# A change to a kernel

A Trainium2 kernel in raw Bass. Each change is traced through the code before it is run; then its result is given, and at the end why.

## The inputs

From the reference program:

~~~python
kernel_name = 'mk_sandwich_d2_jaxref_r8_6d8de4'
~~~

The reference program's inputs, by name, type and shape:

~~~text
L0_attn_x: float32 [8, 512, 128]
L0_attn_W_dt: float32 [128, 128]
L0_attn_b_dt: float32 [128]
L0_attn_W_B: float32 [8, 128]
L0_attn_W_C: float32 [8, 128]
L0_attn_A_log: float32 [128, 8]
L0_attn_D_param: float32 [128]
L0_ffn_wqkv: float32 [2, 128, 1536]
L0_ffn_q_scale: float32 [2, 64]
L0_ffn_k_scale: float32 [2, 64]
L0_ffn_wo: float32 [2, 512, 128]
L0_ffn_ln_g: float32 [2, 128]
L0_ffn_ln_b: float32 [2, 128]
L0_ffn_w1: float32 [2, 128, 682]
L0_ffn_b1: float32 [2, 682]
L0_ffn_w2: float32 [2, 341, 128]
L0_ffn_b2: float32 [2, 128]
L1_attn_W_in: float32 [644, 128]
L1_attn_conv_w: float32 [384, 4]
L1_attn_conv_b: float32 [384]
L1_attn_dt_bias: float32 [4]
L1_attn_A_log: float32 [4]
L1_attn_D: float32 [4]
L1_attn_norm_w: float32 [256]
L1_attn_W_out: float32 [128, 256]
L1_ffn_centroids: float32 [8, 128]
L1_ffn_ln_g: float32 [8, 128]
L1_ffn_ln_b: float32 [8, 128]
L1_ffn_w1: float32 [8, 128, 512]
L1_ffn_b1: float32 [8, 512]
L1_ffn_w2: float32 [8, 512, 128]
L1_ffn_b2: float32 [8, 128]
~~~

## The kernel

This version passes the check below. Parts that the changes do not touch are left out, as marked.

~~~python
import concourse.bass as bass
from concourse import mybir
from collections import namedtuple
from contextlib import ExitStack
F32 = mybir.dt.float32
BF16 = mybir.dt.bfloat16
ALU = mybir.AluOpType
ACT = mybir.ActivationFunctionType
AX = mybir.AxisListType
P = 128
BATCH, SEQ, D = 8, 512, 128
TILES = SEQ // P
EPS = 1e-5
# ... lines 14 to 22 left out
def lead(eng, sem, n):
    for _ in range(n):
        eng.nop().then_inc(sem, 1)
def step(eng, ins, sem, count):
    ins.then_inc(sem, 1)
    eng.wait_ge(sem, count)
class Order:
    def __init__(self, eng, sem, per=0, base=0):
        self.eng, self.sem, self.per, self.base, self.turn, self.n = eng, sem, per, base, 0, 0
    def start(self, turn):
        self.turn, self.n = turn, 0
# ... lines 34 to 38 left out
def spread(ap, axis, n):
    ap = ap.unsqueeze(axis)
    return ap.to_broadcast([n if k == axis else m for k, m in enumerate(ap.shape)])
NT = BATCH * TILES
# ... lines 43 to 72 left out
def normalize(nc, tag, con, y, x, xn):
    GROUPS = 4
    G = NT // GROUPS
    with ExitStack() as ctx:
        sb = lambda n, s: ctx.enter_context(nc.sbuf_tensor(f"{tag}_{n}", s, F32))
        S = semaphores(nc, ctx, tag, "stats0 stats1 own0 own1 veps0 veps1 rstd0 rstd1 offset out added")
# ... lines 79 to 86 left out
        def _(dve):
            def add(g):
# ... lines 89 to 140 left out
def stage0_project(nc, xn_tok, w, con, xnT, dt, dtx):
    with ExitStack() as ctx:
        sb = lambda n, s: ctx.enter_context(nc.sbuf_tensor(n, s, F32))
        S = semaphores(nc, ctx, "p0", "staged0 staged1 xt xT xT_part proj u absu ex ln sp th pad dt dtx")
# ... lines 145 to 178 left out
        def _(act):
# ... lines 180 to 193 left out
            with act.Fori(0, GROUPS // 2) as i:
                for q in range(2):
                    act.wait_ge(S.proj, 2 * i + (q + 1))
                    act.activation(u[:, bass.ds((2 * i + q) * GW, GW)], ps_p[:, q, 0:GW], ACT.Identity,
                                   bias=w["b_dt"]).then_inc(S.u, 1)
# ... lines 199 to 213 left out
def is_at(k, chunk):
    return isinstance(k, int) and k == chunk
def stage0_scan(nc, w, con, xnT, dt, dtx, y):
    with ExitStack() as ctx:
        sb = lambda n, s: ctx.enter_context(nc.sbuf_tensor(n, s, F32))
        pb = lambda n, s: ctx.enter_context(nc.psum_tensor(n, s, F32))
        S = semaphores(nc, ctx, "s0", "arg tanh dA B C dBx sq ones ss root h hC Y out own zero")
        W, ROWS, N = N_STATE * CW, N_STATE * BATCH, N_STATE
# ... lines 222 to 227 left out
        first = sb("s0_first", [P, ROWS])
        sq = sb("s0_sq", [P, ROWS])
        ss, root, scale = sb("s0_ss", [P, BATCH]), sb("s0_root", [P, BATCH]), sb("s0_scale", [P, BATCH])
        psB, psC = pb("s0_psB", [P, 2, 512]), pb("s0_psC", [P, 2, 512])
# ... lines 232 to 245 left out
            def turn(g, q):
                for c in range(GC):
                    k = g * GC + c
                    pool.wait_ge(S.ss, k + 1)
                    pool.tensor_tensor(root[:, :], ss[:, :], con["half"][:, 0:BATCH], ALU.pow).then_inc(S.root, 1)
                    if not is_last(g):
                        decay_argument(k + GC, c)
# ... lines 253 to 268 left out
            def turn(g, q):
                if not is_last(g):
                    for c in range(GC):
                        decay(g * GC + (GC + c), 1 - q, c)
                if not is_at(g, 0):
                    copy_out(g - 1, 1 - q)
# ... lines 275 to 290 left out
            def turn(g, q):
                for c in range(GC):
                    pe.wait_ge(S.sq, g * GC + (c + 1))
                    pe.matmul(psS[:, 0:ROWS], con["ones"], sq[:, :], start=True, stop=True).then_inc(S.ones, 1)
                    for n in range(c * PER, (c + 1) * PER):
                        if not is_at(g, 0):
                            rows_of(psC, w["WC_rep"], g - 1, n, S.hC, S.C)
                        if not is_last(g):
                            rows_of(psB, w["WB_rep"], g + 1, n, S.dBx, S.B)
                    if not is_at(g, 0):
                        for n in range((c - 1) * PER, c * PER):
                            if n >= 0:
                                sum_state(g - 1, 1 - q, n)
                if not is_at(g, 0):
                    for n in range(N - PER, N):
                        sum_state(g - 1, 1 - q, n)
# ... lines 307 to 328 left out
            def turn(g, q):
                dve.wait_ge(S.dBx, g * N + (N + 2))
                if not is_at(g, 0):
                    dve.wait_ge(S.hC, g * N - (N - 2))
                for c in range(GC):
                    k = g * GC + c
                    dA_k, dBx_k = dA[:, q, c, :], dBx[:, q, c, :]
                    before = h[:, q, c - 1, :] if c else h[:, 1 - q, GC - 1, :]
                    own.start(k)
                    dve.wait_ge(S.dA, k + 3)
                    own(dve.tensor_tensor(first[:, :], step_of(dA_k, 0), step_of(before, STEPS - 1), ALU.mult))
                    own(dve.tensor_tensor(first[:, :], first[:, :], step_of(dBx_k, 0), ALU.add))
                    step(dve, dve.tensor_tensor(sq[:, :], first[:, :], first[:, :], ALU.mult), S.sq, k + 1)
                    own(dve.memset(step_of(dA_k, 0), 0.0))
                    dve.wait_ge(S.ones, k + 1)
                    step(dve, dve.tensor_reduce(ss[:, :], psS[:, 0:ROWS].rearrange("p (n b) -> p b n", b=BATCH), AX.X,
                                                ALU.add), S.ss, k + 1)
                    for n in range(c * PER, (c + 1) * PER):
                        if not is_at(g, 0):
                            outputs(g - 1, 1 - q, n)
                        if not is_last(g):
                            inputs(g + 1, 1 - q, n)
                    dve.wait_ge(S.root, k + 1)
                    own(dve.tensor_scalar(scale[:, :], root[:, :], 1e-8, None, ALU.add))
                    own(dve.reciprocal(scale[:, :], scale[:, :]))
                    own(dve.tensor_scalar(scale[:, :], scale[:, :], 20.0, 1.0, ALU.mult, ALU.min))
                    own(dve.tensor_tensor(step_of(dBx_k, 0).rearrange("p (n b) -> p n b", b=BATCH),
                                          first[:, :].rearrange("p (n b) -> p n b", b=BATCH),
                                          spread(scale[:, :], 1, N), ALU.mult))
                    step(dve, dve.tensor_tensor_scan(h[:, q, c, :], dA_k, dBx_k, 0.0, ALU.mult, ALU.add),
                         S.h, k + (2 * GC + 1))
                    own.end()
# ... lines 361 to 369 left out
def stage0_output(nc, y, con, y_tok):
    with ExitStack() as ctx:
        S = semaphores(nc, ctx, "o0", "staged0 staged1 yt y_tok")
# ... lines 373 to 386 left out
        def _(act):
            lead(act, S.y_tok, 2)
            with act.Fori(0, BATCH // 2) as i:
                for q in range(2):
                    act.wait_ge(S.yt, 2 * i + (q + 3))
                    act.copy(y_tok[:, bass.ds((2 * i + q) * TILES, TILES), :],
                             ps[:, q, :].rearrange("p (j d) -> p j d", j=TILES)).then_inc(S.y_tok, 1)
def stage0(nc, xn_tok, y_tok, con, weights):
    with ExitStack() as ctx:
# ... lines 396 to 403 left out
        S = semaphores(nc, ctx, "w0", "load th ex own")
        with nc.Block() as block:
# ... lines 406 to 409 left out
            def _(act):
                act.wait_ge(S.load, 16)
                step(act, act.activation(A16[:, :], alog, ACT.Tanh, scale=0.5 / (5.0 + 1e-8)), S.th, 1)
                act.activation(A16[:, :], A16[:, :], ACT.Exp, scale=10.0).then_inc(S.ex, 1)
            @block.vector
            def _(dve):
                dve.wait_ge(S.load, 16)
                dve.tensor_copy(WBr[:, :, :], spread(wb, 2, P)).then_inc(S.own, 1)
                dve.tensor_copy(WCr[:, :, :], spread(wc, 2, P)).then_inc(S.own, 1)
                dve.tensor_scalar(diagD[:, :], con["ident"], dpar, None, ALU.mult).then_inc(S.own, 1)
                dve.wait_ge(S.ex, 1)
# ... lines 421 to 428 left out
PAIRS = HEADS // 2
HIDDEN = int(D * 4 * 2 / 3)
KH = -(-HIDDEN // P)
W1C = 2 * KH * P
UPC = W1C + 2 * KH + 2
MASKED = -1e30
TINY = 1e-30
LN_EXP_SET = 6
# ... lines 437 to 448 left out
    S = semaphores(nc, ctx, "w1", "load prep tab")
# ... lines 450 to 474 left out
    return dict(S=S, wqk=wqk, wv=wv, wo=wo, w2=w2, b2=b2, up=up, base=base, gain=gain, tab=tab, mask_f=mask_f, mask=mask,
                ident16=ident16, tiny=tiny, pair=pair, pair_ones=pair_ones, hT=hT, ft=ft, v_skew=v_skew, loads=len(loads))
def stage1(nc, z, con, w):
    S, hT, ft, v_skew, tiny, pair, pair_ones = (w[k] for k in ("S", "hT", "ft", "v_skew", "tiny", "pair", "pair_ones"))
    with nc.Block() as block:
        @block.vector
        def _(dve):
# ... lines 482 to 492 left out
            dve.tensor_copy(w["ident16"][:, :], con["ident"]).then_inc(S.prep, 1)
# ... lines 494 to 501 left out
def stage1_layer(nc, tag, z, con, w):
    with ExitStack() as ctx:
        sb = lambda n, s, t=F32: ctx.enter_context(nc.sbuf_tensor(f"{tag}_{n}", s, t))
        pb = lambda n, s: ctx.enter_context(nc.psum_tensor(f"{tag}_{n}", s, F32))
        S = semaphores(nc, ctx, tag, "own zb zT hT hT_half free0 free1 proj vps sq ss ln rn rotC rotS sum tn v "
# ... lines 507 to 512 left out
        rc, rs = sb("rc", [P, 2, SEQ]), sb("rs", [P, 2, SEQ])
# ... lines 514 to 529 left out
        sim, mx, ex, rin, pn, pt, PT = ((S.sim0, S.sim1), (S.max0, S.max1), (S.exp0, S.exp1), (S.rin0, S.rin1),
                                        (S.pn0, S.pn1), (S.pt0, S.pt1), (S.PT0, S.PT1))
        is_first, is_last = (lambda n: is_at(n, 0)), (lambda n: is_at(n, BATCH - 1))
        rows = lambda t, s: t[:, bass.ds(s * TILES, TILES), :]
        @block.sync
        def _(sp):
            sp.dma_start(zb[:, :, :], rows(z, 0)).then_inc(S.zb, 16)
            def turn(n):
                if not is_last(n):
                    ahead = (n + 1) * TILES if isinstance(n, int) else sp.snap((n + 1) * TILES, min_val=0, max_val=NT - TILES)
                    sp.wait_ge(S.zT, n + 1)
                    sp.dma_start(zb[:, :, :], z[:, bass.ds(ahead, TILES), :]).then_inc(S.zb, 16)
                if not is_first(n):
                    shift_tokens(n - 1)
                for hp in range(PAIRS):
                    if not (is_last(n) and hp == PAIRS - 1):
                        skew_v(n * PAIRS + (hp + 1), (hp + 1) % 2)
            def shift_tokens(s):
# ... lines 548 to 550 left out
                sp.dma_start(ft[:, :, 0:h], z[:, bass.ds(tile, TILES), 0:h]).then_inc(S.shift, 16)
                sp.dma_start(ft[1:P, :, h:D], z[0:P - 1, bass.ds(tile, TILES), h:D]).then_inc(S.shift, 16)
                sp.dma_start(ft[0:1, 1:TILES, h:D], z[P - 1:P, bass.ds(tile, TILES - 1), h:D]).then_inc(S.shift, 16)
# ... lines 554 to 561 left out
        def _(pe):
# ... lines 563 to 573 left out
            def transpose_z(n):
                if is_at(n, 0):
                    pe.wait_ge(S.zb, 16)
                else:
                    pe.wait_ge(S.ln, 8 * n + 1)
# ... lines 579 to 591 left out
            def sum_squares(k, c):
                pe.wait_ge(S.sq, 2 * k + (c + 1))
                pe.wait_ge(S.ln, 2 * k + (c + 1))
# ... lines 595 to 601 left out
            def scores(k, h):
                pe.wait_ge(ex[h], k + 1)
# ... lines 604 to 660 left out
            def body(n, hp):
# ... lines 662 to 664 left out
                ahead = not (is_last(n) and hp == PAIRS - 1)
# ... lines 666 to 696 left out
            def turn(n):
                for hp in range(PAIRS):
                    body(n, hp)
# ... lines 700 to 714 left out
        def _(act):
            def load_functions():
                act.add_instruction(mybir.InstLoadActFuncSet(name=nc.get_next_instruction_name(), act_func_set_id=LN_EXP_SET,
                                                             engine=mybir.EngineType.Activation, ins=[], outs=[]))
# ... lines 719 to 721 left out
            def inverse_norm(k, c):
                act.wait_ge(S.ss, 2 * k + (c + 1))
                r, n = (rq[:, :], 2 * TILES) if c == 0 else (rk[:, :], SEQ)
                act.activation(r, psN[:, 0:n], ACT.Ln, bias=w["tiny"][:, :]).then_inc(S.ln, 1)
                act.wait_ge(S.ln, 2 * k + (c + 2))
                act.activation(r, r, ACT.Exp, scale=-0.5).then_inc(S.rn, 1)
            def exponentials(k, h):
                act.wait_ge(mx[h], k + 1)
                for j in range(TILES):
                    last = act.activation(prob[:, h, j, :], psS[:, h, j * P:(j + 1) * P], ACT.Exp,
                                          bias=nmax[:, h, j:j + 1], scale=rqc[:, j, h:h + 1], accum_out=rsum[:, h, j:j + 1])
                last.then_inc(ex[h], 1)
            def copy_probabilities(k, h):
                act.wait_ge(pt[h], k + 1)
                act.copy(probT[:, h, :], psT[:, :]).then_inc(PT[h], 1)
            def copy_z(n):
                act.wait_ge(S.zT, n + 1)
                act.copy(hT[0:64, 0:SEQ], psN[0:64, :]).then_inc(S.hT_half, 1)
                act.copy(hT[64:128, 1:1 + SEQ], psN[64:128, :]).then_inc(S.hT, 1)
            def gate_chunk(n, u, s, c):
# ... lines 742 to 744 left out
                act.activation(gl[:, c, :], psX[:, slot(n, u)[0], 1, :], ACT.Identity,
                               bias=up[:, W1C + KH + c:W1C + KH + c + 1]).then_inc(S.gate, 1)
# ... lines 747 to 750 left out
            def scale_normed(n, u, s):
                sl = slot(n, u)[0]
                act.wait_ge(S.fnt, s + 1)
                act.activation(fnT[:, :], psX[:, sl, 0, :], ACT.Identity, bias=up[:, UPC - 1:UPC],
                               scale=up[:, UPC - 2:UPC - 1]).then_inc(S.fnT, 1)
                act.wait_ge(S.fnT, s + 1)
                act.nop().then_inc(free[sl], 1)
            def body(n, hp):
                k = n * PAIRS + hp
                u, extra = FIRST_USE[hp], (1, 0, 1, 0)[hp]
                ahead = not (is_last(n) and hp == PAIRS - 1)
# ... lines 762 to 787 left out
                act.copy(oT[:, hp, :], psT[:, :]).then_inc(S.oT, 1)
                if hp == 1 and ffn:
                    scale_normed(n, u + 3, n - 1)
            def turn(n):
                for hp in range(PAIRS):
                    body(n, hp)
# ... lines 794 to 810 left out
        def _(pool):
            def add_rotated(k, c):
# ... lines 813 to 816 left out
                pool.tensor_tensor((qkT if c == 0 else rc)[:, c, :], rc[:, c, :], rs[:, c, :], ALU.add).then_inc(S.sum, 1)
# ... lines 818 to 821 left out
            def turn(n):
                for hp in range(PAIRS):
                    k = n * PAIRS + hp
                    ahead = not (is_last(n) and hp == PAIRS - 1)
                    if ahead:
                        add_rotated(k + 1, 0)
                    scale_probabilities(k, 0)
                    if ahead:
                        add_rotated(k + 1, 1)
                    scale_probabilities(k, 1)
                    if hp == 0 and not is_first(n):
                        root(n - 1)
            def root(s):
                pool.wait_ge(S.fvar, s + 1)
                pool.tensor_tensor(frstd[:, :], frstd[:, :], con["mhalf"][:, 0:TILES], ALU.pow).then_inc(S.frs, 1)
# ... lines 837 to 841 left out
        def _(dve):
            own = Order(dve, S.own, MOMENTS)
            def rotate(n, u, k, c):
# ... lines 845 to 847 left out
                dve.tensor_tensor(rs[:, c, :], psX[:, s, 1, :], tab[:, 2 * c + 1, :], ALU.mult).then_inc(S.rotS, 1)
# ... lines 849 to 873 left out
            def invert(k, h):
                dve.wait_ge(ex[h], k + 2)
                dve.reciprocal(rinv[:, h, :], rsum[:, h, :]).then_inc(rin[h], 1)
            def add_to_z(n, u, s, made, sem):
                sl = slot(n, u)[0]
                dve.wait_ge(made, s + 1)
                step(dve, dve.tensor_tensor(rows(z, s), rows(z, s), psX[:, sl, 0, :].rearrange("p (j d) -> p j d", j=TILES),
                                            ALU.add), sem, s + 1)
                dve.nop().then_inc(free[sl], 1)
            def statistics(s):
# ... lines 884 to 889 left out
                dve.tensor_scalar(frstd[:, :], frstd[:, :], EPS, None, ALU.add).then_inc(S.fvar, 1)
# ... lines 891 to 908 left out
            def body(n, hp):
                k = n * PAIRS + hp
                u, extra = FIRST_USE[hp], (1, 0, 1, 0)[hp]
                ahead = not (is_last(n) and hp == PAIRS - 1)
# ... lines 913 to 941 left out
            def turn(n):
                for hp in range(PAIRS):
                    body(n, hp)
# ... lines 945 to 963 left out
def layout1(a, np):
# ... lines 965 to 976 left out
    sign = np.concatenate([-np.ones(DH // 2, f), np.ones(DH // 2, f)])
# ... lines 978 to 1002 left out
INNER, SSTATE, SHEADS, HD, TAPS = 2 * D, 64, 4, 64, 4
GROUPS2 = 4
def sequence_turns(eng, turn):
    turn(0, 0)
    with eng.Fori(0, (BATCH - 2) // 2) as i:
        turn(2 * i + 1, 1)
        turn(2 * i + 2, 0)
    turn(BATCH - 1, 1)
def stage2(nc, xn_tok, y_tok, con, dram):
    with ExitStack() as ctx:
        sb = lambda n, s: ctx.enter_context(nc.sbuf_tensor(f"s2_{n}", s, F32))
        S = semaphores(nc, ctx, "s2", "load prep xin0 xin1 xt xT dtp u absu ex ln dt a prod evac taps conv silu "
                  "xtok Xdt Btok R seg cum G E dec Gm M Cdec Xs Y St decayed state skip yg sqr ms rv rs out y")
        WC = 2 * INNER + 2 * SSTATE + SHEADS
        win = sb("win", [P, WC])
        small = sb("small", [P, GROUPS2 * (TAPS + 1) + 2 * SHEADS + 2 + 2])
        cw = small[:, 0:GROUPS2 * (TAPS + 1)].rearrange("p (g t) -> p g t", g=GROUPS2)
        o = GROUPS2 * (TAPS + 1)
        dt_bias, Alog, Dcol, norm_w = (small[:, o:o + 4], small[:, o + 4:o + 8], small[:, o + 8:o + 10], small[:, o + 10:o + 12])
        wout = sb("wout", [P, 2, D])
        tri, strict = sb("tri", [P, P]), sb("strict", [P, P])
        A = sb("A", [P, SHEADS])
        xin = sb("xin", [P, 2, TILES, D])
        xT = sb("xT", [P, SEQ])
        craw = sb("craw", [P, GROUPS2, TAPS - 1 + SEQ])
        acc = sb("acc", [P, GROUPS2, SEQ])
        xc = sb("xc", [P, 2, GROUPS2, SEQ])
        zs = sb("zs", [P, 2, 2, SEQ])
        u, au = sb("u", [P, TILES, SHEADS]), sb("au", [P, TILES, SHEADS])
        dt, a = sb("dt", [P, 2, TILES, SHEADS]), sb("a", [P, 2, TILES, SHEADS])
        Xdt, Xs = sb("Xdt", [P, SHEADS, HD]), sb("Xs", [P, SHEADS, HD])
        Btok = sb("Btok", [P, SSTATE])
        R, E, M = (sb(n, [P, SHEADS, P]) for n in ("R", "E", "M"))
        Gm = sb("Gm", [P, P])
        dec, Cdec = sb("dec", [64, SHEADS, P]), sb("Cdec", [64, SHEADS, P])
        state = sb("state", [64, 2, SHEADS, HD])
        yg, ysq = sb("yg", [P, 2, SEQ]), sb("ysq", [P, 2, SEQ])
        rs = sb("rs", [P, TILES])
        with nc.Block() as block:
            @block.sync
            def _(sp):
                for dst, name in ((win[:, :], "m_in"), (small[:, :], "m_small"), (wout[:, :, :], "m_out"),
                                  (tri[:, :], "m_tri"), (strict[:, :], "m_strict")):
                    sp.dma_start(dst, dram[name]).then_inc(S.load, 16)
            @block.scalar
            def _(act):
                act.wait_ge(S.load, 5 * 16)
                act.activation(A[:, :], Alog, ACT.Exp).then_inc(S.prep, 1)
            @block.vector
            def _(dve):
                dve.memset(craw[:, :, 0:TAPS - 1], 0.0).then_inc(S.decayed, 1)
                dve.wait_ge(S.load, 5 * 16)
                for h in range(2):
                    dve.tensor_scalar(wout[:, h, :], wout[:, h, :], norm_w[:, h:h + 1], None, ALU.mult).then_inc(S.decayed, 1)
                dve.wait_ge(S.prep, 1)
                dve.tensor_scalar(A[:, :], A[:, :], -1.0, None, ALU.mult).then_inc(S.decayed, 1)
        pb = lambda n, s: ctx.enter_context(nc.psum_tensor(f"s2_{n}", s, F32))
        psA = pb("psA", [P, 2, 512])
        psX = pb("psX", [P, 512])
        psG = pb("psG", [P, 512])
# ... lines 1063 to 1069 stand in the diff
        xins = S.xin0, S.xin1
        @block.sync
        def _(sp):
# ... lines 1073 to 1099 stand in the diff
                    t = slice(c * P, (c + 1) * P)
                    if c == 0:
                        pe.wait_ge(S.silu, b * 4 + 8)
                    pe.wait_ge(S.Xdt, k + 1)
                    pe.wait_ge(S.Btok, k + 1)
                    for h in range(2):
                        pe.transpose(psX[:, h * P:(h + 1) * P], xc[:, q, 2 + h, t], con["ident"])
                    pe.transpose(psX[:, 2 * P:2 * P + SSTATE], xc[0:64, q, 0, t], con["ident"][0:64, 0:64]).then_inc(S.xtok, 1)
                    pe.wait_ge(S.state, k + 1)
                    pe.matmul(psG[:, 0:P], xc[0:64, q, 0, t], xc[0:64, q, 1, t], start=True, stop=True,
# ... lines 1110 to 1122 stand in the diff
                        pe.matmul(psG[0:64, ST0:ST0 + SHEADS * HD], Btok[:, :], Xs[:, :, :], start=True, stop=True,
                                  skip_group_check=True).then_inc(S.St, 1)
                    else:
                        pe.nop().then_inc(S.St, 1)
                    pe.wait_ge(S.M, k + 1)
                    pe.wait_ge(S.Cdec, k + 2)
                    if c == 0:
                        pe.wait_ge(S.yg, b + 1)
                    for h in range(SHEADS):
                        out = psY[h % 2 * 64:h % 2 * 64 + 64, h // 2, t]
                        last = pe.matmul(out, Xdt[:, h, :], M[:, h, :], start=True, stop=c == 0, skip_group_check=True)
# ... lines 1134 to 1177 stand in the diff
                    act.wait_ge(S.seg, k + 1)
                    act.wait_ge(S.Xs, k + 1)
                    act.activation(E[:, :, :], psE[:, :].rearrange("p (h i) -> p h i", h=SHEADS), ACT.Exp).then_inc(S.E, 1)
                    act.wait_ge(S.cum, k + 2)
# ... lines 1182 to 1200 stand in the diff
                    pool.wait_ge(S.cum, k + 1)
                    pool.tensor_tensor(R[:, :, :], spread(tri[:, :], 1, SHEADS), spread(a[:, q, c, :], 2, P),
                                       ALU.mult).then_inc(S.R, 1)
                    pool.wait_ge(S.dec, k + 2)
# ... lines 1205 to 1241 stand in the diff
                    dve.wait_ge(S.xtok, k + 1)
                    dve.wait_ge(S.Y, k + 1)
                    step(dve, dve.tensor_tensor(Xdt[:, :, :], psX[:, 0:SHEADS * HD].rearrange("p (h d) -> p h d", h=SHEADS),
                                                spread(dt[:, q, c, :], 2, HD), ALU.mult), S.Xdt, k + 2)
# ... lines 1246 to 1251 stand in the diff
                                      ALU.mult).then_inc(S.Xs, 1)
                    dve.wait_ge(S.M, k + 1)
                    dve.wait_ge(S.St, k + 2)
                    add = psG[0:64, ST0:ST0 + SHEADS * HD].rearrange("p (h d) -> p h d", h=SHEADS)
                    if c == 0:
                        step(dve, dve.tensor_copy(state[:, 0, :, :], add), S.state, k + 2)
                    elif c < TILES - 1:
                        dve.wait_ge(S.dec, k + 2)
                        step(dve, dve.tensor_tensor(state[:, c % 2, :, :], state[:, (c - 1) % 2, :, :],
                                                    dec[:, :, P - 1:P].to_broadcast([64, SHEADS, HD]), ALU.mult),
                             S.decayed, 4 + b * 2 + c)
# ... lines 1263 to 1292 stand in the diff
    w = np.concatenate([cw, cb[:, None]], 1)
    zero = np.zeros((64, TAPS + 1), f)
    conv = np.concatenate([w[INNER:INNER + 64], zero, w[INNER + 64:], zero, w[:P], w[P:INNER]], 0)
    row = lambda v: np.tile(v[None], (P, 1))
    two = lambda v: v.reshape(2, P).T
    return {
        "m_in": a["L1_attn_W_in"].T,
        "m_small": np.concatenate([conv.reshape(GROUPS2, P, TAPS + 1).transpose(1, 0, 2).reshape(P, -1),
                                   row(a["L1_attn_dt_bias"]), row(a["L1_attn_A_log"]),
                                   two(np.repeat(a["L1_attn_D"], HD)), two(a["L1_attn_norm_w"])], 1),
        "m_out": a["L1_attn_W_out"].T.reshape(2, P, D).transpose(1, 0, 2),
        "m_tri": np.triu(np.ones((P, P), f)),
        "m_strict": np.tril(np.ones((P, P), f), -1),
    }
EXPERTS, FF = 8, 512
KF = FF // P
EC = 2 * FF + KF + 2
def stage3_route(nc, x_tok, xn_tok, con, centT, xT, gates):
    with ExitStack() as ctx:
        sb = lambda n, s: ctx.enter_context(nc.sbuf_tensor(f"g3_{n}", s, F32))
        S = semaphores(nc, ctx, "g3", "n0 n1 x0 x1 xt nt raw xT aff affs ex own")
        raw_in, norm_in = sb("raw_in", [P, 2, TILES, D]), sb("norm_in", [P, 2, TILES, D])
        rawT = sb("rawT", [P, 2, SEQ])
        aff, score = sb("aff", [P, NT, EXPERTS]), sb("score", [P, NT, EXPERTS])
        top, alpha = sb("top", [P, NT]), sb("alpha", [P, NT])
        pb = lambda n: ctx.enter_context(nc.psum_tensor(f"g3_{n}", [P, 2, 512], F32))
        ps_x, ps_n, ps_a = pb("ps_x"), pb("ps_n"), pb("ps_a")
        block = ctx.enter_context(nc.Block())
        @block.sync
        def _(sp):
            with sp.Fori(0, BATCH // 2) as i:
                for q in range(2):
                    b = 2 * i + q
                    sp.wait_ge(S.nt, b + 1)
                    sp.dma_start(raw_in[:, q, :, :], x_tok[:, bass.ds(b * TILES, TILES), :]).then_inc((S.x0, S.x1)[q], 16)
                    sp.dma_start(norm_in[:, q, :, :], xn_tok[:, bass.ds(b * TILES, TILES), :]).then_inc((S.n0, S.n1)[q], 16)
        @block.tensor
        def _(pe):
            lead(pe, S.nt, 2)
            with pe.Fori(0, BATCH // 2) as i:
                for q in range(2):
                    b = 2 * i + q
                    pe.wait_ge(S.xT, b + 1)
                    pe.wait_ge((S.x0, S.x1)[q], i * 16 + 16)
                    for j in range(TILES):
                        last = pe.transpose(ps_x[:, q, j * P:(j + 1) * P], raw_in[:, q, j, :], con["ident"])
                    last.then_inc(S.xt, 1)
                    pe.wait_ge((S.n0, S.n1)[q], i * 16 + 16)
                    for j in range(TILES):
                        last = pe.transpose(ps_n[:, q, j * P:(j + 1) * P], norm_in[:, q, j, :], con["ident"])
# ... lines 1343 to 1345 left out
                    for j in range(TILES):
                        last = pe.matmul(ps_a[:, q, j * EXPERTS:(j + 1) * EXPERTS], rawT[:, q, j * P:(j + 1) * P], centT,
                                         start=True, stop=True, skip_group_check=True)
                    last.then_inc(S.aff, 1)
        @block.scalar
        def _(act):
            lead(act, S.xT, 2)
            with act.Fori(0, BATCH // 2) as i:
                for q in range(2):
                    b = 2 * i + q
                    act.wait_ge(S.xt, b + 1)
                    act.copy(rawT[:, q, :], ps_x[:, q, :]).then_inc(S.raw, 1)
                    act.wait_ge(S.nt, b + 3)
                    act.copy(xT[:, bass.ds(b * SEQ, SEQ)], ps_n[:, q, :]).then_inc(S.xT, 1)
            act.wait_ge(S.own, 1)
            act.activation(alpha[:, :], top[:, :], ACT.Exp, scale=-1.0).then_inc(S.ex, 1)
        @block.vector
        def _(dve):
            lead(dve, S.affs, 2)
            with dve.Fori(0, BATCH // 2) as i:
                for q in range(2):
                    b = 2 * i + q
                    dve.wait_ge(S.aff, b + 1)
                    dve.tensor_copy(aff[:, bass.ds(b * TILES, TILES), :],
# ... lines 1370 to 1373 left out
            own(dve.tensor_tensor(score[:, :, :], aff[:, :, :], spread(top[:, :], 2, EXPERTS), ALU.is_equal))
            own(dve.tensor_tensor(score[:, :, :], score[:, :, :], spread(con["countdown"], 1, NT), ALU.mult))
            dve.wait_ge(S.ex, 1)
            own(dve.tensor_reduce(top[:, :], score[:, :, :], AX.X, ALU.max))
            own(dve.tensor_tensor(score[:, :, :], score[:, :, :], spread(top[:, :], 2, EXPERTS), ALU.is_equal))
# ... lines 1379 to 1386 left out
def stage3_experts(nc, con, dram, xT, gates, acc):
    with ExitStack() as ctx:
        sb = lambda n, s: ctx.enter_context(nc.sbuf_tensor(f"e3_{n}", s, F32))
        S = semaphores(nc, ctx, "e3", " ".join(f"w{e}" for e in range(EXPERTS)) + " x up hA hV down acc own")
# ... lines 1391 to 1414 left out
        def _(pe):
# ... lines 1416 to 1423 left out
            def turn(b):
                for e in range(EXPERTS):
                    m = b * EXPERTS + e
                    if following(b, e):
                        ups(*following(b, e))
                    else:
                        pe.wait_ge(S.hA, m + 2)
                        pe.wait_ge(S.hV, m + 2)
                    pe.wait_ge(S.acc, m + 1)
                    for j in range(TILES):
                        for f in range(KF):
                            last = pe.matmul(ps_d[:, e % 2, j * P:(j + 1) * P], hid[:, e % 2, f, j * P:(j + 1) * P], w2(e, f),
                                             start=f == 0, stop=f == KF - 1)
                    last.then_inc(S.down, 1)
# ... lines 1438 to 1442 left out
            def turn(b):
                for e in range(EXPERTS):
                    m = b * EXPERTS + e
                    act.wait_ge(S.down, m + 1)
                    for f in range(ACT_F):
                        act.wait_ge(S.up, m * KF + (f + 1))
                        last = act.activation(hid[:, e % 2, f, :], ps_u[:, f, :], ACT.Relu, bias=b1(e, f))
                    last.then_inc(S.hA, 1)
# ... lines 1451 to 1455 left out
        def _(dve):
            def affine(b, e):
                dve.tensor_scalar(xe[:, e % 2, :], xT[:, bass.ds(b * SEQ, SEQ)], wts[:, e, EC - 2:EC - 1],
                                  wts[:, e, EC - 1:EC], ALU.mult, ALU.add).then_inc(S.x, 1)
            def add(b, e):
# ... lines 1461 to 1467 left out
                last.then_inc(S.acc, 1)
                dve.wait_ge(S.acc, m + 3)
            def turn(b):
                for e in range(EXPERTS):
                    m = b * EXPERTS + e
                    if following(b, e):
                        affine(*following(b, e))
                    dve.wait_ge(S.down, m + 1)
                    for f in range(ACT_F, KF):
                        dve.wait_ge(S.up, m * KF + (f + 1))
                        last = dve.tensor_scalar(hid[:, e % 2, f, :], ps_u[:, f, :], b1(e, f), 0.0, ALU.add, ALU.max)
                    last.then_inc(S.hV, 1)
                    if preceding(b, e):
                        add(*preceding(b, e))
# ... lines 1482 to 1489 left out
def stage3_biases(nc, con, gates, b2, x, y):
    with ExitStack() as ctx:
        S = semaphores(nc, ctx, "b3", "gt gT bias sum")
# ... lines 1493 to 1497 left out
        def _(pe):
            for i in range(NT // TB):
                pe.transpose(ps_t[:, i, 0:P], gates[:, i * TB:(i + 1) * TB, :].rearrange("p t e -> p (t e)"),
                             con["ident"]).then_inc(S.gt, 1)
            for i in range(NT // TB):
                pe.wait_ge(S.gT, i + 1)
                for j in range(TB // TILES):
                    if i:
                        pe.wait_ge(S.sum, (i - 1) * (TB // TILES) + j + 1)
                    pe.matmul(ps[:, j, :], gT[:, i, :], b2[:, j * TILES:(j + 1) * TILES, :].rearrange("p t d -> p (t d)"),
                              start=True, stop=True).then_inc(S.bias, 1)
        @block.scalar
        def _(act):
            for i in range(NT // TB):
                act.wait_ge(S.gt, i + 1)
                act.copy(gT[:, i, :], ps_t[:, i, 0:P]).then_inc(S.gT, 1)
        @block.vector
        def _(dve):
            for i in range(NT // TILES):
                t = slice(i * TILES, (i + 1) * TILES)
                dve.wait_ge(S.bias, i + 1)
                dve.tensor_tensor(y[:, t, :], x[:, t, :], ps[:, i % (TB // TILES), :].rearrange("p (j d) -> p j d", j=TILES),
                                  ALU.add).then_inc(S.sum, 1)
def stage3(nc, xn_tok, y_tok, con, dram):
    with ExitStack() as ctx:
        sb = lambda n, s: ctx.enter_context(nc.sbuf_tensor(f"s3_{n}", s, F32))
        S = semaphores(nc, ctx, "s3", "load b2")
        small = sb("small", [P, EXPERTS])
        xT, gates = sb("xT", [P, BATCH * SEQ]), sb("gates", [P, NT, EXPERTS])
# ... lines 1527 to 1553 left out
def build(nc, x, consts, w0, out, extra):
    with ExitStack() as ctx:
        sb = lambda n, s, t=F32: ctx.enter_context(nc.sbuf_tensor(n, s, t))
        x_tok, xn_tok, y_tok = (sb(n, [P, NT, D]) for n in ("x_tok", "xn_tok", "y_tok"))
        kc = sb("con_sb", [P, 2 * P + 2 * 64 + 1 + 8])
        con = dict(ident=kc[:, 0:P], ones=kc[:, P:2 * P], half=kc[:, 2 * P:2 * P + 64],
                   mhalf=kc[:, 2 * P + 64:2 * P + 128], clamp_dt=kc[:, 2 * P + 128:2 * P + 129],
                   countdown=kc[:, 2 * P + 129:2 * P + 137])
        S = semaphores(nc, ctx, "io", "load store")
# ... lines 1563 to 1615 left out
~~~

## The check

Each version is built for the chip and then run in the instruction-level simulator with its race detector on. The run must end, and the outputs must be finite and agree with the reference within bounds. A version can fail by a data race, a semaphore race, a deadlock, NaN or inf, wrong values, a read of memory that it has not written, or a refusal by the build. The simulator fills memory that was never written with NaN and refuses most reads of bytes that still belong to an earlier tile.

## Change 1, to the kernel above

~~~diff
--- before.py
+++ after.py
@@ -1063,7 +1063,7 @@
         psE, psC = pb("psE", [P, 512]), pb("psC", [P, 512])
         psY = pb("psY", [P, 2, 512])
         ST0 = P
-        psO = psE
+        psO, psM = psA[:, 0, :], psA[:, 1, :]
         block = ctx.enter_context(nc.Block())
         PROD = [(2 * INNER, 64), (2 * INNER + SSTATE, 64), (INNER, P), (INNER + P, P), (0, P), (P, P)]
         rows = lambda g: slice(0, PROD[g][1])
@@ -1073,27 +1073,47 @@
             with sp.Fori(0, BATCH // 2) as i:
                 for q in range(2):
                     b = 2 * i + q
-                    sp.wait_ge(S.y, b + 1)
+                    sp.wait_ge(S.xt, b + 1)
                     sp.dma_start(xin[:, q, :, :], xn_tok[:, bass.ds(b * TILES, TILES), :]).then_inc(xins[q], 16)
         @block.tensor
         def _(pe):
-            def front(b, q, half_b):
-                pe.wait_ge(xins[q], half_b * 16 + 16)
-                pe.wait_ge(S.evac, b * 6 + 1)
-                for j in range(TILES):
-                    last = pe.transpose(psA[:, 0, j * P:(j + 1) * P], xin[:, q, j, :], con["ident"])
-                last.then_inc(S.xt, 1)
-                pe.wait_ge(S.xT, b + 1)
-                pe.wait_ge(S.evac, b * 6 + 2)
-                for j in range(TILES):
-                    last = pe.matmul(psA[:, 1, j * SHEADS:(j + 1) * SHEADS], xT[:, j * P:(j + 1) * P],
-                                     win[:, WC - SHEADS:WC], start=True, stop=True, skip_group_check=True)
-                last.then_inc(S.dtp, 1)
-                for g, (col, m) in enumerate(PROD):
+            def front(b, q, half_b, part):
+                if part == 0:
+                    pe.wait_ge(xins[q], half_b * 16 + 16)
+                    pe.wait_ge(S.evac, b * 6 + 1)
+                    if not is_at(b, 0) and not is_at(b, 1):
+                        pe.wait_ge(S.y, b - 1)
+                        pe.wait_ge(S.rv, b - 1)
+                    for j in range(TILES):
+                        last = pe.transpose(psA[:, 0, j * P:(j + 1) * P], xin[:, q, j, :], con["ident"])
+                    last.then_inc(S.xt, 1)
+                    pe.wait_ge(S.xT, b + 1)
+                    pe.wait_ge(S.evac, b * 6 + 2)
+                    for j in range(TILES):
+                        last = pe.matmul(psA[:, 1, j * SHEADS:(j + 1) * SHEADS], xT[:, j * P:(j + 1) * P],
+                                         win[:, WC - SHEADS:WC], start=True, stop=True, skip_group_check=True)
+                    last.then_inc(S.dtp, 1)
+                    return
+                for g in (2 * part - 2, 2 * part - 1):
+                    col, m = PROD[g]
                     pe.wait_ge(S.evac, b * 6 + (g + 1))
                     if g == 1:
                         pe.wait_ge(S.u, b + 1)
                     pe.matmul(psA[0:m, g % 2, :], win[:, col:col + m], xT[:, :], start=True, stop=True).then_inc(S.prod, 1)
+            def close(s):
+                ahead = s if is_at(s, BATCH - 1) else s + 1
+                pe.wait_ge(S.evac, ahead * 6 + 8)
+                pe.wait_ge(S.sqr, s + 1)
+                for j in range(TILES):
+                    for h in range(2):
+                        last = pe.matmul(psM[:, j:j + 1], ysq[:, h, j * P:(j + 1) * P], con["ones"][:, 0:1],
+                                         start=h == 0, stop=h == 1, skip_group_check=True)
+                last.then_inc(S.ms, 1)
+                for j in range(TILES):
+                    for h in range(2):
+                        last = pe.matmul(psO[:, j * P:(j + 1) * P], yg[:, h, j * P:(j + 1) * P], wout[:, h, :],
+                                         start=h == 0, stop=h == 1)
+                last.then_inc(S.out, 1)
             def back(b, q):
                 for c in range(TILES):
                     k = b * TILES + c
@@ -1110,13 +1130,13 @@
                               skip_group_check=True).then_inc(S.G, 1)
                     pe.wait_ge(S.R, k + 1)
                     pe.wait_ge(S.E, k + 1)
-                    if c == 0:
-                        pe.wait_ge(S.y, b + 2)
                     pe.matmul(psE[:, :], strict[:, :], R[:, :, :], start=True, stop=True).then_inc(S.seg, 1)
                     pe.wait_ge(S.dec, k + 1)
-                    if c == 0:
-                        pe.wait_ge(S.rv, b + 1)
                     pe.matmul(psC[0:64, :], con["ones"][:, 0:64], R[:, :, :], start=True, stop=True).then_inc(S.cum, 1)
+                    if c == 0 and not is_at(b, 0):
+                        close(b - 1)
+                    if not is_at(b, BATCH - 1):
+                        front(b + 1, 1 - q, (b + 1 - (1 - q)) // 2 if isinstance(b, int) else (b + q) >> 1, c)
                     if c < TILES - 1:
                         pe.wait_ge(S.Xs, k + 2)
                         pe.wait_ge(S.Btok, k + 2)
@@ -1134,44 +1154,38 @@
                         if c:
                             last = pe.matmul(out, state[:, (c - 1) % 2, h, :], Cdec[:, h, :], start=False, stop=True, skip_group_check=True)
                     last.then_inc(S.Y, 1)
-                pe.wait_ge(S.sqr, b + 1)
-                for j in range(TILES):
-                    for h in range(2):
-                        last = pe.matmul(psC[:, j:j + 1], ysq[:, h, j * P:(j + 1) * P], con["ones"][:, 0:1],
-                                         start=h == 0, stop=h == 1, skip_group_check=True)
-                last.then_inc(S.ms, 1)
-                pe.wait_ge(S.E, b * TILES + TILES + 1)
-                for j in range(TILES):
-                    for h in range(2):
-                        last = pe.matmul(psO[:, j * P:(j + 1) * P], yg[:, h, j * P:(j + 1) * P], wout[:, h, :],
-                                         start=h == 0, stop=h == 1)
-                last.then_inc(S.out, 1)
-            def turn(b, q):
-                if not is_at(b, BATCH - 1):
-                    front(b + 1, 1 - q, (b + 1 - (1 - q)) // 2 if isinstance(b, int) else (b + q) >> 1)
-                back(b, q)
+            lead(pe, S.xt, 2)
             lead(pe, S.cum, 1)
             lead(pe, S.St, 1)
             lead(pe, S.Y, 1)
-            front(0, 0, 0)
-            sequence_turns(pe, turn)
+            for part in range(4):
+                front(0, 0, 0, part)
+            sequence_turns(pe, back)
+            close(BATCH - 1)
         @block.scalar
         def _(act):
-            def front(b, q):
-                act.wait_ge(S.xt, b + 1)
-                act.copy(xT[:, :], psA[:, 0, :]).then_inc(S.xT, 1)
-                act.wait_ge(S.absu, b + 1)
-                step(act, act.activation(au[:, :, :], au[:, :, :], ACT.Exp, scale=-1.0), S.ex, b + 1)
-                act.activation(au[:, :, :], au[:, :, :], ACT.Ln, bias=1.0).then_inc(S.ln, 1)
-                for g in range(6):
+            def load_functions():
+                act.add_instruction(mybir.InstLoadActFuncSet(name=nc.get_next_instruction_name(), act_func_set_id=LN_EXP_SET,
+                                                             engine=mybir.EngineType.Activation, ins=[], outs=[]))
+            def front(b, q, part):
+                if part == 0:
+                    act.wait_ge(S.xt, b + 3)
+                    act.copy(xT[:, :], psA[:, 0, :]).then_inc(S.xT, 1)
+                    act.wait_ge(S.absu, b + 1)
+                    step(act, act.activation(au[:, :, :], au[:, :, :], ACT.Exp, scale=-1.0), S.ex, b + 1)
+                    act.activation(au[:, :, :], au[:, :, :], ACT.Ln, bias=1.0).then_inc(S.ln, 1)
+                    return
+                for g in (2 * part - 2, 2 * part - 1):
                     act.wait_ge(S.prod, b * 6 + (g + 1))
                     if g < GROUPS2:
                         act.copy(craw[rows(g), g, TAPS - 1:], psA[rows(g), g % 2, :]).then_inc(S.evac, 1)
                     else:
                         act.activation(zs[:, q, g - 4, :], psA[:, g % 2, :], ACT.Silu).then_inc(S.evac, 1)
-                for g in range(GROUPS2):
-                    act.wait_ge(S.conv, b * 4 + (g + 1))
-                    act.activation(xc[rows(g), q, g, :], acc[rows(g), g, :], ACT.Silu).then_inc(S.silu, 1)
+                if part == 3:
+                    for g in range(GROUPS2):
+                        act.wait_ge(S.conv, b * 4 + (g + 1))
+                        act.activation(xc[rows(g), q, g, :], acc[rows(g), g, :], ACT.Silu).then_inc(S.silu, 1)
+                    load_functions()
             def back(b, q):
                 for c in range(TILES):
                     k = b * TILES + c
@@ -1182,19 +1196,27 @@
                     act.wait_ge(S.Cdec, k + 1)
                     act.wait_ge(S.state, k + 1)
                     act.activation(dec[:, :, :], psC[0:64, :].rearrange("p (h i) -> p h i", h=SHEADS), ACT.Exp).then_inc(S.dec, 1)
+                    if not is_at(b, BATCH - 1):
+                        front(b + 1, 1 - q, c)
                 act.wait_ge(S.yg, b + 2)
+                if not is_at(b, 0):
+                    act.wait_ge(S.ms, b)
                 act.activation(ysq[:, :, :], yg[:, :, :], ACT.Square).then_inc(S.sqr, 1)
             lead(act, S.evac, 2)
             lead(act, S.E, 1)
             lead(act, S.dec, 1)
             lead(act, S.silu, 4)
-            front(0, 0)
-            sequence_turns(act, lambda b, q: (None if is_at(b, BATCH - 1) else front(b + 1, 1 - q), back(b, q)))
+            load_functions()
+            for part in range(4):
+                front(0, 0, part)
+            sequence_turns(act, back)
         @block.gpsimd
         def _(pool):
             def back(b, q):
                 for c in range(TILES):
                     k = b * TILES + c
+                    if c == 1 and not is_at(b, 0):
+                        root(b - 1)
                     if c == 0:
                         pool.wait_ge(S.a, b + 1)
                         pool.wait_ge(S.silu, b * 4 + 8)
@@ -1205,37 +1227,50 @@
                     pool.wait_ge(S.Y, k + 1)
                     pool.tensor_tensor(Cdec[:, :, :], dec[:, :, :], spread(xc[0:64, q, 1, c * P:(c + 1) * P], 1, SHEADS),
                                        ALU.mult).then_inc(S.Cdec, 1)
-                pool.wait_ge(S.rv, b + 2)
+            def root(s):
+                pool.wait_ge(S.rv, s + 1)
                 pool.tensor_tensor(rs[:, :], rs[:, :], con["mhalf"][:, 0:TILES], ALU.pow).then_inc(S.rs, 1)
             lead(pool, S.Cdec, 1)
             sequence_turns(pool, back)
+            root(BATCH - 1)
         @block.vector
         def _(dve):
-            def front(b, q):
+            def step_input(b):
                 dve.wait_ge(S.dtp, b + 1)
                 step(dve, dve.tensor_tensor(u[:, :, :], psA[:, 1, 0:TILES * SHEADS].rearrange("p (j h) -> p j h", h=SHEADS),
                                             spread(dt_bias, 1, TILES), ALU.add), S.u, b + 1)
                 dve.scalar_tensor_tensor(out=au[:, :, :], in0=u[:, :, :], scalar=-1.0, in1=u[:, :, :], op0=ALU.mult,
                                          op1=ALU.max).then_inc(S.absu, 1)
-                for g in range(GROUPS2):
-                    r, first = rows(g), (b * GROUPS2 + g) * (TAPS - 1)
-                    dve.wait_ge(S.evac, b * 6 + (g + 3))
-                    dve.wait_ge(S.silu, b * 4 + (g + 1))
-                    step(dve, dve.tensor_scalar(acc[r, g, :], craw[r, g, TAPS - 1:], cw[r, g, TAPS - 1:TAPS],
-                                                cw[r, g, TAPS:TAPS + 1], ALU.mult, ALU.add), S.taps, first + 1)
-                    for t in range(1, TAPS):
-                        ins = dve.scalar_tensor_tensor(out=acc[r, g, :], in0=craw[r, g, TAPS - 1 - t:TAPS - 1 - t + SEQ],
-                                                       scalar=cw[r, g, TAPS - 1 - t:TAPS - t], in1=acc[r, g, :],
-                                                       op0=ALU.mult, op1=ALU.add)
-                        if t < TAPS - 1:
-                            step(dve, ins, S.taps, first + (t + 1))
-                        else:
-                            ins.then_inc(S.conv, 1)
-                    if g == 0:
-                        dve.wait_ge(S.ln, b + 1)
-                        step(dve, dve.scalar_tensor_tensor(out=dt[:, q, :, :], in0=u[:, :, :], scalar=0.0, in1=au[:, :, :],
-                                                           op0=ALU.max, op1=ALU.add), S.dt, b + 1)
-                        dve.tensor_tensor(a[:, q, :, :], dt[:, q, :, :], spread(A[:, :], 1, TILES), ALU.mult).then_inc(S.a, 1)
+            def step_sizes(b, q):
+                dve.wait_ge(S.ln, b + 1)
+                step(dve, dve.scalar_tensor_tensor(out=dt[:, q, :, :], in0=u[:, :, :], scalar=0.0, in1=au[:, :, :],
+                                                   op0=ALU.max, op1=ALU.add), S.dt, b + 1)
+                dve.tensor_tensor(a[:, q, :, :], dt[:, q, :, :], spread(A[:, :], 1, TILES), ALU.mult).then_inc(S.a, 1)
+            def convolve(b, g):
+                r, first = rows(g), (b * GROUPS2 + g) * (TAPS - 1)
+                dve.wait_ge(S.evac, b * 6 + (g + 3))
+                dve.wait_ge(S.silu, b * 4 + (g + 1))
+                step(dve, dve.tensor_scalar(acc[r, g, :], craw[r, g, TAPS - 1:], cw[r, g, TAPS - 1:TAPS],
+                                            cw[r, g, TAPS:TAPS + 1], ALU.mult, ALU.add), S.taps, first + 1)
+                for t in range(1, TAPS):
+                    ins = dve.scalar_tensor_tensor(out=acc[r, g, :], in0=craw[r, g, TAPS - 1 - t:TAPS - 1 - t + SEQ],
+                                                   scalar=cw[r, g, TAPS - 1 - t:TAPS - t], in1=acc[r, g, :],
+                                                   op0=ALU.mult, op1=ALU.add)
+                    if t < TAPS - 1:
+                        step(dve, ins, S.taps, first + (t + 1))
+                    else:
+                        ins.then_inc(S.conv, 1)
+            def close(s):
+                dve.wait_ge(S.rs, s + 1)
+                dve.wait_ge(S.out, s + 1)
+                for j in range(TILES):
+                    t = bass.ds(s * TILES + j, 1)
+                    last = dve.scalar_tensor_tensor(out=y_tok[:, t, :].squeeze(1), in0=psO[:, j * P:(j + 1) * P],
+                                                    scalar=rs[:, j:j + 1], in1=xn_tok[:, t, :].squeeze(1), op0=ALU.mult, op1=ALU.add)
+                last.then_inc(S.y, 1)
+            def mean_squares(s):
+                dve.wait_ge(S.ms, s + 1)
+                dve.tensor_scalar(rs[:, :], psM[:, 0:TILES], 1.0 / INNER, EPS, ALU.mult, ALU.add).then_inc(S.rv, 1)
             def back(b, q):
                 for c in range(TILES):
                     k = b * TILES + c
@@ -1246,6 +1281,11 @@
                     dve.tensor_copy(Btok[:, :], psX[:, 2 * P:2 * P + SSTATE]).then_inc(S.Btok, 1)
                     dve.wait_ge(S.G, k + 1)
                     step(dve, dve.tensor_tensor(Gm[:, :], psG[:, 0:P], tri[:, :], ALU.mult), S.Gm, k + 1)
+                    ahead = not is_at(b, BATCH - 1)
+                    if c == 1 and ahead:
+                        step_sizes(b + 1, 1 - q)
+                    if c >= 2 and ahead:
+                        convolve(b + 1, 2 * c - 3)
                     dve.wait_ge(S.E, k + 2)
                     dve.tensor_tensor(M[:, :, :], E[:, :, :], spread(Gm[:, :], 1, SHEADS), ALU.mult).then_inc(S.M, 1)
                     dve.tensor_tensor(Xs[:, :, :], Xdt[:, :, :], E[:, :, P - 1:P].to_broadcast([P, SHEADS, HD]),
@@ -1263,30 +1303,31 @@
                         step(dve, dve.tensor_tensor(state[:, c % 2, :, :], state[:, c % 2, :, :], add, ALU.add), S.state, k + 2)
                     else:
                         dve.nop().then_inc(S.state, 1)
+                    if c == 0 and not is_at(b, 0):
+                        mean_squares(b - 1)
+                        close(b - 1)
+                    if c == 0 and ahead:
+                        step_input(b + 1)
+                    if c in (1, 2) and ahead:
+                        convolve(b + 1, 2 * c - 2)
                 dve.wait_ge(S.Y, b * TILES + (TILES + 1))
                 for h in range(2):
                     dve.scalar_tensor_tensor(out=yg[:, h, :], in0=xc[:, q, 2 + h, :], scalar=Dcol[:, h:h + 1],
                                              in1=psY[:, h, :], op0=ALU.mult, op1=ALU.add).then_inc(S.skip, 1)
                 dve.wait_ge(S.skip, b * 2 + 2)
                 step(dve, dve.tensor_tensor(yg[:, :, :], yg[:, :, :], zs[:, q, :, :], ALU.mult), S.yg, b + 2)
-                dve.wait_ge(S.ms, b + 1)
-                dve.tensor_scalar(rs[:, :], psC[:, 0:TILES], 1.0 / INNER, EPS, ALU.mult, ALU.add).then_inc(S.rv, 1)
-                dve.wait_ge(S.rs, b + 1)
-                dve.wait_ge(S.out, b + 1)
-                for j in range(TILES):
-                    last = dve.scalar_tensor_tensor(out=y_tok[:, bass.ds(b * TILES + j, 1), :].squeeze(1),
-                                                    in0=psO[:, j * P:(j + 1) * P], scalar=rs[:, j:j + 1],
-                                                    in1=xin[:, q, j, :], op0=ALU.mult, op1=ALU.add)
-                last.then_inc(S.y, 1)
-            lead(dve, S.rv, 1)
             lead(dve, S.Xdt, 1)
             lead(dve, S.Btok, 1)
             lead(dve, S.Xs, 1)
             lead(dve, S.state, 1)
             lead(dve, S.yg, 1)
-            lead(dve, S.y, 2)
-            front(0, 0)
-            sequence_turns(dve, lambda b, q: (None if is_at(b, BATCH - 1) else front(b + 1, 1 - q), back(b, q)))
+            step_input(0)
+            step_sizes(0, 0)
+            for g in range(GROUPS2):
+                convolve(0, g)
+            sequence_turns(dve, back)
+            mean_squares(BATCH - 1)
+            close(BATCH - 1)
 def layout2(a, np):
     f = np.float32
     cw, cb = a["L1_attn_conv_w"], a["L1_attn_conv_b"]
~~~

### Trace

**1. Hunks in order.**
- `psO, psM` move to the banks `psA[:,0]` and `psA[:,1]`.
- SP: the `xin` load waits on `S.xt` instead of `S.y`.
- PE: `front` splits into parts 0–3 and gains `S.y`/`S.rv` waits. A new `close(s)` writes psM and psO.
- PE `back`: the c==0 waits on `S.y` and `S.rv` go. `close(b-1)` and `front(b+1, part c)` are inserted after the `cum` matmul.
- PE tail removed. `lead(xt, 2)` is added, with four front parts before the turns and `close(7)` after.
- ACT: `front` is split, waits `xt >= b+3`, and table loads are added.
- ACT `back`: `front(b+1, c)` follows `dec`, and `ms >= b` precedes Square.
- Pool: `root(b-1)` sits at the start of c==1, with `rv >= s+1`, and `root(7)` comes last.
- DVE: split into `step_input`, `step_sizes`, `convolve`, `close` and `mean_squares`. `close` reads `xn_tok`. The leads on `rv` and `y` go.

**2. `S.xt` and `xin`.** With lead 2, the transposes of batch b leave xt = b+3, which matches the ACT wait. SP's load of batch b waits xt ≥ b+1, meaning the transposes of b−2, the last reader of that slot now that DVE reads `xn_tok`. The slot is protected.

**3. Does the root placement form a cycle?** Turn b=1, chunk c=0 (k=4).
- DVE order: Xdt, Btok, Gm, M, Xs, state, `mean_squares(0)`, then `close(0)`, which waits `rs >= 1`.
- Pool order: R(4), `Cdec(4)` (waits dec ≥ 6 and Y ≥ 5), then `root(0)`, which waits `rv >= 1`.
- Y ≥ 5 with lead 1 means Y of chunk 3, done in turn 0.
- dec(4) needs cum(4), which PE issues before `close(0)`, and ACT issues dec(4) before its front part.
- Pool therefore reaches `root(0)` independently of DVE's `close`.

What DVE needs before `mean_squares(0)` is traced next.

**4. DVE's wait on `S.St` against PE's inserted work.** The printed DVE line is `dve.wait_ge(S.St, k + 2)`, placed before the state copy. With `lead(pe, S.St, 1)`, St = k+2 is reached by the St matmul of chunk k itself. For k=4 the wait is St ≥ 6.

PE order in c==0 after the change is: cum, `close(b-1)`, `front(b+1, part 0)`, then `wait Xs`, `wait Btok` and the St matmul. St(k) therefore comes after all of part 0. Part 0 contains:
- `wait xins`, `wait evac >= b*6+1`.
- For a front batch other than the integers 0 and 1: `wait y >= b-1`, `wait rv >= b-1`.
- Transposes, `wait xT`, `wait evac`, then the dtp matmuls.

On DVE, the lines `mean_squares(b - 1)` and `close(b - 1)` are inserted after the `if c == 0 / elif / else` state block, so they come after the St wait of the same chunk.

**5. Turn b=0, c=0.**
- There is no PE `close`. `front(1, part 0)` is called with the integer 1, so `is_at(1,1)` holds and the y/rv waits are skipped.
- evac ≥ 7: lead 2 plus 6 evacuations of batch 0 gives 8.
- xT ≥ 2: ACT issues the copy after dec(0), with xt ≥ 4, which is met.
- ACT then waits `absu >= 2`. DVE's `step_input(1)` supplies it after state(0), which needs St(0), and PE reaches St(0) once Xs(0) is in. Xs(0) needs only E(0), issued earlier.

Chunk 0 of turn 0 completes.

**6. Turn 0, c=1 to 3.**
- c=1: PE part 1 writes g=0 and g=1 (evac ≥ 7 and 8, u ≥ 2). DVE `step_sizes(1)` waits ln ≥ 2, done in ACT part 0. `convolve(1,0)` waits evac ≥ 9, given by ACT part 1, and silu ≥ 5 against a count of 8.
- c=2: `convolve(1,1)` needs evac ≥ 10. `convolve(1,2)` needs evac ≥ 11, from ACT part 2 after dec(2).
- c=3: `convolve(1,3)` needs evac ≥ 12. ACT part 3 raises evac to 14, then waits conv 5 to 8. All four convolutions precede M(3) on DVE and depend on nothing later in ACT's stream.
- ACT Square(0) waits yg ≥ 2, which follows Y(3).

Turn 0 ends with sqr = 1, y = 0 and rv = 0, since both leads were removed.

**7. Turn b=1, c=0: can PE pass part 0?** `sequence_turns` runs `turn(2*i+1, 1)` with i=0, so b=1 is a loop expression and the front batch is 2.
- PE `close(0)`: ahead = 1, evac ≥ 14 is met and sqr ≥ 1 is met. ms becomes 1 and out becomes 1.
- PE `front(2, part 0)`: the batch is not an integer, so the waits are emitted: `y >= 1` and `rv >= 1`.
- rv is incremented only in `mean_squares`, and y only in DVE `close`. The first calls are `mean_squares(0)` and `close(0)` at the end of DVE's chunk k=4.
- To reach them, DVE must pass `dve.wait_ge(S.St, 6)`. St stands at 1 + 4 = 5, counting the nop increment of chunk 3.
- The sixth increment is the St matmul of k=4, which PE issues only after part 0 returns.

PE waits for y ≥ 1, y needs DVE past St ≥ 6, and St = 6 needs PE past y ≥ 1. This corrects the opening left in step 3: Pool reaches `root(0)`, but `rv` never becomes 1. The cycle lies in program order on two engines and holds on every schedule.

**8. Does anything fail before the cycle? PSUM banks in turn 0.**
- The transposes of batch 1 into bank `psA[:,0]` follow evac ≥ 7, the Silu read of g=4.
- The dtp matmuls into `psA[:,1]` follow evac ≥ 8.
- g=0 overwrites `psA[:,0]` after the earlier xT wait, and g=1 waits on u.
- PE `close(0)` writes both banks after evac ≥ 14, the last ACT reads.
- In psM each column's h=0/h=1 pair finishes before the next `start`, so clearing the written-bits loses no partial sum.

No bank access is left unordered.

**9. Removed waits and moved writes.**
- The `S.y` and `S.rv` waits before psE and psC guarded the old psO and psC aliasing, which is gone. psE keeps `E >= k+1` and psC keeps `dec >= k+1`.
- `au`: DVE rewrites it in `step_input(1)` after `step_sizes(0)`, which ran through `step` on `S.dt`.
- `u` is read by `step_sizes(1)` after the `S.u` step.
- `craw` g for batch 1 is written after ACT's silu waits on conv of batch 0.
- `xc[:,1]` and `zs[:,1]` are first writes.
- `xT` is rewritten after xt = 4. The PSUM page states that matmuls complete in program order, so the prod matmuls of batch 0 have finished reading it.
- The `yg` rewrite against PE `close` reads comes at the end of turn 1, beyond the cycle.

**10. Initial DVE order.** `step_sizes(0)` now precedes `convolve(0,0)` and needs ln ≥ 1 from ACT part 0, which needs absu from `step_input(0)`. The chain is acyclic.

**11. Build.** `InstLoadActFuncSet` is built with the same arguments as in stage 1. No space is added. `xn_tok` is a written SBUF tensor and legal as `in1` beside one PSUM input. The loop waits `b-1` and `ahead*6+8` are plain expressions. Register use is not determinable from the printed lines.

**12. Forecast.** No race appears in the prologue, in turn 0 or in the reachable part of turn 1. The wait cycle at b=1, c=0 between PE's `y >= 1` / `rv >= 1` and DVE's `St >= 6` is certain on every schedule. The run is expected to deadlock.

Verdict before the run: it deadlocks (chance of passing: 3 in 100).

### Result

The version deadlocked.

~~~text
DeadlockException: Deadlock detected!
simulate(): machine quiescent with 9 timeline(s) still parked — deadlock:
  Core 0: DVE waits for PE, PE waits for DVE.
  The program has branches, so an instruction said to be still to come may never run.
  Core 0: DVE is stuck at I-9776 (TensorCopy, kernel.py:1297): s2_St (Sem134) is 5 and must be >= 6. PE I-8700 (Matmult, kernel.py:1143) would add 1, but comes 13 instructions after I-8681, where PE is stuck; 11 more instructions would add to it.
  Core 0: PE is stuck at I-8681 (EventSemaphore, just before kernel.py:1088): s2_y (Sem144) is 0 and must be >= 1. DVE I-9823 (TensorScalarPtr, kernel.py:1268) would add 1, but comes 11 instructions after I-9776, where DVE is stuck; 3 more instructions would add to it.
  Core 0: PL is stuck at I-9492 (TensorTensor, kernel.py:1232): s2_rv (Sem141) is 0 and must be >= 1. DVE I-9779 (TensorScalarPtr, kernel.py:1273) would add 1, but comes 2 instructions after I-9776, where DVE is stuck; 3 more instructions would add to it.
  Core 0: SP is stuck at I-13013 (FusedRegOps, just before kernel.py:1077): s2_xt (Sem106) is 4 and must be >= 5. PE I-8685 (Matmult, kernel.py:1088) would add 1, but comes 4 instructions after I-8681, where PE is stuck; 1 more instruction would add to it.
  Core 0: ACT is stuck at I-923
~~~

## Trying a fix

Step 7 found this cycle: the message's PE wait on s2_y (0, must be 1) and DVE wait on s2_St (5, must be 6) are its two ends. DVE's `mean_squares(b - 1)` and `close(b - 1)` must precede the `S.St` wait; PE's guard on the shared banks stays.

~~~diff
--- before.py
+++ after.py
@@ -1283,4 +1283,7 @@
                     step(dve, dve.tensor_tensor(Gm[:, :], psG[:, 0:P], tri[:, :], ALU.mult), S.Gm, k + 1)
                     ahead = not is_at(b, BATCH - 1)
+                    if c == 0 and not is_at(b, 0):
+                        mean_squares(b - 1)
+                        close(b - 1)
                     if c == 1 and ahead:
                         step_sizes(b + 1, 1 - q)
@@ -1304,7 +1307,4 @@
                     else:
                         dve.nop().then_inc(S.state, 1)
-                    if c == 0 and not is_at(b, 0):
-                        mean_squares(b - 1)
-                        close(b - 1)
                     if c == 0 and ahead:
                         step_input(b + 1)
~~~

At k=4 DVE needs only `ms`, `out` and `rs` after Gm. PE issues `close(0)` before waiting on `y`; Pool reaches `root(0)` through dec(4) and Cdec(4), neither needing Xs(4) or St(4). PE then passes part 0 and issues St(4). Counts are unchanged, and `close(7)` follows DVE's last reads through `yg` and `sqr`. The remaining risk is a fault in later turns that the deadlock hid, such as a race or activation-table trouble; success remains likely. Chance of passing: 85 in 100.

The patched version passed the check.

The patched version ends within the check's bounds, so no later fault showed; it was not run on a chip. It cures the fault: both waits remain, and DVE now raises `rv` and `y` ahead of its St wait. In c == 0, M and Xs on DVE now queue behind `out` and `rs`. "must precede the `S.St` wait" is too strong: PE could instead issue part 0 after its St matmul, letting DVE pass that wait first.

## Why change 1 failed

The deciding rule comes from the code: a wait cannot be met by an increment that stands behind it in a cycle through the engines' program orders, here those of PE and DVE.

The St wait also stands in the passing kernel. There, from turn 1 on, PE's `S.y` wait was met by an increment at the end of DVE's previous turn, before that St wait.

The cycle holds on any schedule, so a chip would hang too (not run); the Trainium skill's "Debugging Trainium Hangs" lists unsatisfiable semaphore waits as a cause of hangs.

The trace in hindsight. Step 7 decided it, built on step 4's ordering of the St matmul behind part 0.

Step 5 is false in "Xs(0) needs only E(0)": `Xs` also reads `Xdt`, and on DVE it stands behind xtok ≥ 1, Y ≥ 1 and G ≥ 1. All were met, so the conclusion holds.

The result settles step 11's doubt on registers, since the version was built and ran, and confirms step 3: Pool is parked at `root(0)`.

To carry over. When a change interleaves the next batch's work into a loop and moves a closing step later on another engine, take each wait that is new or whose increment has moved, find the instruction that meets it, and list the waits ahead of that instruction in its own stream. Follow those waits in the same way, and see whether one can be met only by an instruction that stands behind the first wait. Where an `is_at` guard skips a wait on some trips, include the first trip on which it no longer does.
